# A change to a kernel

A Trainium2 kernel in Tile. Each change is traced through the code before it is run; then its result is given, and at the end why.

## The kernel

This version passes the check below. Parts that the changes do not touch are left out, as marked.

~~~python
import math
from collections import deque
from contextlib import ExitStack
import concourse.bass as bass
import concourse.tile as tile
from concourse import mybir
from concourse.masks import make_identity
from concourse._compat import with_exitstack
F32 = mybir.dt.float32
BF16 = mybir.dt.bfloat16
I32 = mybir.dt.int32
AF = mybir.ActivationFunctionType
ALU = mybir.AluOpType
AX = mybir.AxisListType
PSUM = bass.MemoryType.PSUM
P = 128
D = 128
TPG = 4
GT = TPG * P
LN_EPS = 1e-5
FP4_BLOCK = 16
TIE_DOWN = 1.0 - 2.0**-22
ROUND_HALF = 1.5 * 2.0**22
EXP_BITS = 0x7F800000
MASKED = -1e30
class Steps:
    def __init__(self):
        self.todo = deque()
        self.n = 0
    def add(self, gen):
        self.todo.append(gen)
    def step(self):
        while self.todo:
            try:
                next(self.todo[0])
                return True
            except StopIteration:
                self.todo.popleft()
        return False
    def drain(self):
        while self.step():
            pass
@with_exitstack
def adaln_two_layers(ctx: ExitStack, tc: tile.TileContext, ins, out: bass.AP):
    nc = tc.nc
    X = ins["L0_attn_X"].flatten_outer_dims()
    NTOK = X.shape[0]
    NG = NTOK // GT
    NB = ins["L0_c"].shape[0]
    HID0 = ins["L0_ffn_w_gate"].shape[0]
    HCH = [(c, min(P, HID0 - c)) for c in range(0, HID0, P)]
    NBLK0 = HID0 // FP4_BLOCK
    NEXP = ins["L1_ffn_gate_w"].shape[0]
    ACTIVE = NEXP - 4
    HID1 = ins["L1_ffn_w1"].shape[2]
    NCH = ACTIVE * HID1 // P
    HEADS, G, C = 16, 16, 8
    HPT = P // HEADS
    NPOS = HEADS * G
    SCALE0 = 1.0 / math.sqrt(D)
    SCALE1 = 1.0 / math.sqrt(2.0 * D)
    const = ctx.enter_context(tc.tile_pool(name="const", bufs=1))
    xpool = ctx.enter_context(tc.tile_pool(name="xres", bufs=1))
    ln = ctx.enter_context(tc.tile_pool(name="ln", bufs=3))
    def const_load(name, src, shape):
        t = const.tile(shape, F32, tag=name, name=name)
        nc.sync.dma_start(t, src)
        return t
    mod_in = ctx.enter_context(ExitStack())
    mp = mod_in.enter_context(tc.tile_pool(name="mod", bufs=1))
    mps = mod_in.enter_context(tc.tile_pool(name="modps", bufs=2, space=PSUM))
    def mod_load(name, src, shape):
        t = mp.tile(shape, F32, tag=name, name=name)
        nc.sync.dma_start(t, src)
        return t
    c_sb = [mod_load(f"c{l}", ins[f"L{l}_c"], [NB, D]) for l in range(2)]
    wmod_sb = [mod_load(f"wmod{l}", ins[f"L{l}_wmod"], [D, 6 * D]) for l in range(2)]
    xg = []
    for g in range(NG):
        xg.append(xpool.tile([P, TPG, D], F32, tag=f"x{g}", name=f"x{g}"))
    def load_x(g):
        nc.sync.dma_start(xg[g], X[g * GT : (g + 1) * GT, :].rearrange("(i p) d -> p i d", p=P))
    load_x(0)
# ... lines 84 to 92 left out
    for which in ("gate", "up"):
        t = const.tile([P, len(HCH), D], F32, tag=f"wraw{which}", name=f"wraw{which}")
        for ci, (c0, cn) in enumerate(HCH):
            nc.sync.dma_start(t[:cn, ci, :], ins[f"L0_ffn_w_{which}"][c0 : c0 + cn, :])
        ffn_raw[which] = t
    ffn_raw["down"] = const_load("wrawdown", ins["L0_ffn_w_down"], [D, HID0])
    wqkv = const_load("wqkv", ins["L1_attn_qkv_kernel"], [D, 3 * D])
    bqkv = const_load("bqkv", ins["L1_attn_qkv_bias"][0].partition_broadcast(P), [P, 3 * D])
    ident = const.tile([P, P], F32, tag="ident", name="ident")
    make_identity(nc, ident)
    mhalf = const.tile([P, TPG], F32, tag="mhalf", name="mhalf")
    nc.gpsimd.memset(mhalf, -0.5)
    modT = []
    for l in range(2):
        sc = mp.tile([NB, D], F32, tag=f"sc{l}", name=f"sc{l}")
        nc.scalar.activation(sc, c_sb[l], AF.Silu)
        pt = mps.tile([P, 512], F32, tag="mps", name=f"mps_t{l}")
        nc.tensor.transpose(pt[:, :NB], sc, ident[:NB, :NB])
        scT = mp.tile([D, NB], F32, tag=f"scT{l}", name=f"scT{l}")
        nc.vector.tensor_copy(scT, pt[:, :NB])
        pm = mps.tile([P, 512], F32, tag="mps", name=f"mps_m{l}")
# ... lines 114 to 121 left out
        m = const.tile([D, 6, NB], F32, tag=f"mod{l}", name=f"mod{l}")
# ... lines 123 to 125 left out
        for k in (2, 5):
            mag = mp.tile([D, NB], F32, tag=f"mag{l}{k}", name=f"mag{l}{k}")
            nc.scalar.activation(mag, m[:, k, :], AF.Abs)
            nc.vector.tensor_scalar_max(mag, mag, 0.25)
            sgn = mp.tile([D, NB], F32, tag=f"sgn{l}{k}", name=f"sgn{l}{k}")
# ... lines 131 to 134 left out
    def layernorm(g, tag):
        x = xg[g]
        st = ln.tile([P, TPG, 6], F32, tag="st", name=f"st{tag}{g}")
        mv = ln.tile([P, TPG, 2], F32, tag="mv", name=f"mv{tag}{g}")
        for i in range(TPG):
            nc.vector.bn_stats(st[:, i, :], x[:, i, :])
            nc.vector.bn_aggr(mv[:, i, :], st[:, i, :])
        rstd = ln.tile([P, TPG], F32, tag="rstd", name=f"rstd{tag}{g}")
        nc.vector.tensor_scalar_add(rstd, mv[:, :, 1], LN_EPS)
        nc.gpsimd.tensor_tensor(rstd, rstd, mhalf, ALU.pow)
        xn = ln.tile([P, TPG, D], F32, tag="xn", name=f"xn{tag}{g}")
        for i in range(TPG):
            nc.vector.tensor_scalar(
                xn[:, i, :], x[:, i, :], mv[:, i, 0:1], rstd[:, i : i + 1], ALU.subtract, ALU.mult
            )
        return xn
    def transposed(ps, src):
        for i in range(TPG):
            nc.tensor.transpose(ps[:, i * P : (i + 1) * P], src(i), ident)
    def modulated(dst, ps, mod, k, g):
        for h in range(2):
            b = 2 * g + h
            nc.scalar.activation(
                dst[:, h * 256 : (h + 1) * 256],
                ps[:, h * 256 : (h + 1) * 256],
                AF.Identity,
                bias=mod[:, k, b : b + 1],
                scale=mod[:, k + 1, b : b + 1],
            )
    def gated(dst, src, mod, k, g):
        for h in range(2):
            b = 2 * g + h
            nc.scalar.activation(
                dst[:, h * 256 : (h + 1) * 256],
                src[:, h * 256 : (h + 1) * 256],
                AF.Copy,
                scale=mod[:, k, b : b + 1],
            )
    def spread(ps, col):
        nc.tensor.transpose(ps, col.to_broadcast([D, P]), ident)
    def run(preps, mains):
        for _ in preps(0):
            pass
        for g in range(len(xg)):
            ahead = Steps()
            if g + 1 < len(xg):
                ahead.add(preps(g + 1))
            for _ in mains(g):
                ahead.step()
            ahead.drain()
    with ExitStack() as ph:
        sb2 = ph.enter_context(tc.tile_pool(name="a_sb2", bufs=2))
        sb4 = ph.enter_context(tc.tile_pool(name="a_sb4", bufs=4))
        ps = ph.enter_context(tc.tile_pool(name="a_ps", bufs=4, space=PSUM))
        ps_s = ph.enter_context(tc.tile_pool(name="a_ps_s", bufs=2, space=PSUM))
        ps_t = ph.enter_context(tc.tile_pool(name="a_ps_t", bufs=2, space=PSUM))
        made = {}
        def a_prep(g):
            xn = layernorm(g, "a")
            yield
            pt = ps.tile([P, 512], F32, tag="ps", name=f"a_xt{g}")
            transposed(pt, lambda i: xn[:, i, :])
            hT = sb2.tile([D, GT], F32, tag="hT", name=f"a_hT{g}")
            modulated(hT, pt, modT[0], 0, g)
            yield
            pq = ps.tile([P, 512], F32, tag="ps", name=f"a_pq{g}")
            nc.tensor.matmul(pq, lhsT=wq, rhs=hT, start=True, stop=True)
            qT = sb2.tile([D, GT], F32, tag="qT", name=f"a_qT{g}")
            nc.vector.tensor_scalar_add(qT, pq, bq)
            pk = ps.tile([P, 512], F32, tag="ps", name=f"a_pk{g}")
            nc.tensor.matmul(pk, lhsT=wk, rhs=hT, start=True, stop=True)
            kT = sb2.tile([D, GT], F32, tag="kT", name=f"a_kT{g}")
            nc.scalar.activation(kT, pk, AF.Identity, bias=bk)
            yield
            pv = ps.tile([P, TPG, D], F32, tag="ps", name=f"a_pv{g}")
            for i in range(TPG):
                nc.tensor.matmul(pv[:, i, :], lhsT=hT[:, i * P : (i + 1) * P], rhs=wv, start=True, stop=True)
            v = sb2.tile([P, TPG, D], F32, tag="v", name=f"a_v{g}")
            nc.vector.tensor_tensor(v, pv, bv.unsqueeze(1).to_broadcast([P, TPG, D]), ALU.add)
            made[g] = qT, kT, v
        def a_main(g):
            qT, kT, v = made.pop(g)
            probs = []
            for h in range(2):
                s = ps_s.tile([P, 2, 256], F32, tag="s", name=f"a_s{g}_{h}")
# ... lines 220 to 227 left out
                nm = sb4.tile([P, 2], F32, tag="nm", name=f"a_nm{g}_{h}")
                nc.vector.tensor_reduce(nm, s, AX.X, ALU.max, negate=True)
                nc.vector.tensor_scalar_mul(nm, nm, SCALE0)
                p = sb4.tile([P, 2, 256], F32, tag="p", name=f"a_p{g}_{h}")
                sm = sb4.tile([P, 2], F32, tag="sm", name=f"a_sm{g}_{h}")
# ... lines 233 to 237 left out
                rs = sb4.tile([P, 2], F32, tag="rs", name=f"a_rs{g}_{h}")
# ... lines 239 to 243 left out
            av = ps.tile([P, 512], F32, tag="ps", name=f"a_av{g}")
            for h in range(2):
                pt = ps_t.tile([P, 2, 256], F32, tag="pt", name=f"a_pt{g}_{h}")
# ... lines 247 to 251 left out
                pT = sb4.tile([P, 2, 256], F32, tag="pT", name=f"a_pT{g}_{h}")
# ... lines 253 to 262 left out
            oT = sb2.tile([D, GT], F32, tag="oT", name=f"a_oT{g}")
            gated(oT, av, modT[0], 2, g)
            yield
            po = ps.tile([P, 512], F32, tag="ps", name=f"a_po{g}")
# ... lines 267 to 270 left out
    with ExitStack() as ph:
        wsb = ph.enter_context(tc.tile_pool(name="b_w", bufs=1))
        sb2 = ph.enter_context(tc.tile_pool(name="b_sb2", bufs=2))
        sb3 = ph.enter_context(tc.tile_pool(name="b_sb3", bufs=3))
        ps = ph.enter_context(tc.tile_pool(name="b_ps", bufs=4, space=PSUM))
        ps_g = ph.enter_context(tc.tile_pool(name="b_ps_g", bufs=2, space=PSUM))
        ps_u = ph.enter_context(tc.tile_pool(name="b_ps_u", bufs=2, space=PSUM))
        def fp4(pool, dst, src, n, p, tag, name):
            F = FP4_BLOCK
            sc = pool.tile([p, n], F32, tag=f"sc{tag}", name=f"sc{name}")
            nc.vector.tensor_reduce(sc, src, AX.X, ALU.max, apply_absolute_value=True)
            nc.vector.tensor_scalar(sc, sc, 1.0 / 6.0, 1e-12, ALU.mult, ALU.max)
            r = pool.tile([p, n], F32, tag=f"r{tag}", name=f"r{name}")
            nc.vector.reciprocal(r, sc)
            xn = pool.tile([p, n, F], F32, tag=f"xn{tag}", name=f"qx{name}")
# ... lines 286 to 288 left out
            k = pool.tile([p, n, F], F32, tag=f"k{tag}", name=f"qk{name}")
# ... lines 290 to 295 left out
        for which in ("gate", "up"):
            t = wsb.tile([D, HID0], F32, tag=f"w{which}T", name=f"w{which}T")
            pw = ps.tile([P, 512], F32, tag="ps", name=f"b_pw{which}")
            for ci, (c0, cn) in enumerate(HCH):
                wq4 = wsb.tile([P, D], F32, tag=f"wz{which}{ci}", name=f"wz{which}{ci}")
# ... lines 301 to 305 left out
        wq4 = wsb.tile([P, HID0], F32, tag="wzdown", name="wzdown")
        blocks = lambda a: a.rearrange("p (n f) -> p n f", f=FP4_BLOCK)
        fp4(sb2, blocks(wq4), blocks(ffn_raw["down"]), NBLK0, P, "wd", "wdown")
        wdT = wsb.tile([P, len(HCH), D], F32, tag="wdT", name="wdT")
        for ci, (c0, cn) in enumerate(HCH):
            pw = ps.tile([P, 512], F32, tag="ps", name=f"b_pwd{ci}")
            nc.tensor.transpose(pw[:cn, :D], wq4[:, c0 : c0 + cn], ident)
            nc.scalar.copy(wdT[:cn, ci, :], pw[:cn, :D])
        made, quantised = {}, {}
        def b_prep(g):
            xn = layernorm(g, "b")
            yield
            bc = ps.tile([P, 2, 2, D], F32, tag="ps", name=f"b_bc{g}")
# ... lines 319 to 321 left out
            hm = sb2.tile([P, TPG, D], F32, tag="hm", name=f"b_hm{g}")
# ... lines 323 to 331 left out
            hq = sb2.tile([P, TPG, D], F32, tag="hq", name=f"b_hq{g}")
# ... lines 333 to 335 left out
            pt = ps.tile([P, 512], F32, tag="ps", name=f"b_xt{g}")
            transposed(pt, lambda i: hq[:, i, :])
            hT = sb2.tile([D, GT], F32, tag="hT", name=f"b_hT{g}")
            nc.scalar.copy(hT, pt)
            made[g] = hT
        def b_main(g):
            hT = made.pop(g)
            hh = sb2.tile([P, TPG, HID0], F32, tag="hh", name=f"b_hh{g}")
            for i in range(TPG):
                tok = slice(i * P, (i + 1) * P)
                pg = ps_g.tile([P, 512], F32, tag="g", name=f"b_pg{g}_{i}")
                nc.tensor.matmul(pg[:, :HID0], lhsT=hT[:, tok], rhs=wT["gate"], start=True, stop=True)
                pu = ps_u.tile([P, 512], F32, tag="u", name=f"b_pu{g}_{i}")
                nc.tensor.matmul(pu[:, :HID0], lhsT=hT[:, tok], rhs=wT["up"], start=True, stop=True)
                sl = sb3.tile([P, HID0], F32, tag="sl", name=f"b_sl{g}_{i}")
# ... lines 351 to 353 left out
            hq2 = sb2.tile([P, TPG, HID0], F32, tag="hq2", name=f"b_hq2{g}")
# ... lines 355 to 362 left out
        def b_down(g):
            hq2 = quantised.pop(g)
            hq2T = sb2.tile([P, len(HCH), GT], F32, tag="hq2T", name=f"b_hq2T{g}")
            py = ps.tile([P, 512], F32, tag="ps", name=f"b_py{g}")
            for ci, (c0, cn) in enumerate(HCH):
                pt = ps.tile([P, 512], F32, tag="ps", name=f"b_pt{g}_{ci}")
# ... lines 369 to 375 left out
            oT = sb2.tile([D, GT], F32, tag="oT", name=f"b_oT{g}")
            gated(oT, py, modT[0], 5, g)
            po = ps.tile([P, 512], F32, tag="ps", name=f"b_po{g}")
# ... lines 379 to 383 left out
    dw = ctx.enter_context(tc.tile_pool(name="d_w", bufs=1))
    with ExitStack() as ph:
        one = ph.enter_context(tc.tile_pool(name="c_one", bufs=1))
        sb2 = ph.enter_context(tc.tile_pool(name="c_sb2", bufs=2))
        sb3 = ph.enter_context(tc.tile_pool(name="c_sb3", bufs=3))
        sb4 = ph.enter_context(tc.tile_pool(name="c_sb4", bufs=4))
        ps = ph.enter_context(tc.tile_pool(name="c_ps", bufs=1, space=PSUM))
        ps_s = ph.enter_context(tc.tile_pool(name="c_ps_s", bufs=3, space=PSUM))
        ps_o = ph.enter_context(tc.tile_pool(name="c_ps_o", bufs=1, space=PSUM))
        w1 = dw.tile([D, ACTIVE, HID1], F32, tag="w1", name="w1")
        nc.sync.dma_start(w1, ins["L1_ffn_w1"][:ACTIVE].rearrange("e d h -> d e h"))
        w3 = dw.tile([D, ACTIVE, HID1], F32, tag="w3", name="w3")
        nc.sync.dma_start(w3, ins["L1_ffn_w3"][:ACTIVE].rearrange("e d h -> d e h"))
        w2 = dw.tile([P, NCH, D], F32, tag="w2", name="w2")
        nc.sync.dma_start(
            w2, ins["L1_ffn_w2"][:ACTIVE].flatten_outer_dims().rearrange("(c p) d -> p c d", p=P)
        )
        wr = dw.tile([NEXP, D], F32, tag="wr", name="wr")
        nc.sync.dma_start(wr, ins["L1_ffn_gate_w"])
        L = 32
        R = 8
        NBK = TPG * 4
        NU = TPG * 2
        assert L == 2 * 2 * R and P == G * R == 4 * L
        identb = one.tile([P, P], BF16, tag="identb", name="identb")
        nc.vector.tensor_copy(identb, ident)
        pos = one.tile([P, G, R], F32, tag="pos", name="pos")
        nc.gpsimd.iota(
            pos, pattern=[[1, G], [G, R]], base=0, channel_multiplier=0, allow_small_or_imprecise_dtypes=True
        )
        posf = pos.rearrange("p g r -> p (g r)")
        pw = ps.tile([P, 512], F32, tag="ps", name="c_pos")
        nc.tensor.transpose(pw[:, :P], posf, ident)
        posp = one.tile([P, 1], F32, tag="posp", name="posp")
        nc.vector.tensor_copy(posp, pw[:, 0:1])
        mask_q = one.tile([P, 2, P], BF16, tag="mask_q", name="mask_q")
        mask_k = one.tile([P, 2, P], BF16, tag="mask_k", name="mask_k")
# ... lines 421 to 423 left out
        VS = C + 1
        toks = []
        for i in range(2):
            t = one.tile([P, G, 2, L], F32, tag=f"tok{i}", name=f"tok{i}")
# ... lines 428 to 431 left out
        made, outs = {}, {}
        def c_prep(g):
            xn = layernorm(g, "c")
            yield
            pt = ps.tile([P, 512], F32, tag="ps", name=f"c_xt{g}")
            transposed(pt, lambda i: xn[:, i, :])
            hT = sb2.tile([D, GT], F32, tag="hT", name=f"c_hT{g}")
            modulated(hT, pt, modT[1], 0, g)
            yield
            qkT = sb3.tile([P, 2, NBK, P], F32, tag="qkT", name=f"c_qkT{g}")
            qT, kT = qkT[:, 0, :, :], qkT[:, 1, :, :]
            v = sb3.tile([P, NBK, 4, L], F32, tag="v", name=f"c_v{g}")
            made[g] = qT, kT, v
            for i in range(TPG):
                pq = ps.tile([P, 512], F32, tag="ps", name=f"c_pq{g}_{i}")
                nc.tensor.matmul(
                    pq[:, : 3 * D], lhsT=hT[:, i * P : (i + 1) * P], rhs=wqkv, start=True, stop=True
                )
                split = lambda a: a.rearrange("p (g t c) -> p g t c", g=G, t=3)
                tok = toks[i % 2]
                src, bias = split(pq[:, : 3 * D]), split(bqkv)
                nc.vector.tensor_tensor(tok[:, :, 0, 0:C], src[:, :, 0, :], bias[:, :, 0, :], ALU.add)
                nc.vector.tensor_tensor(
                    tok[:, :, 1, 0 : 2 * VS].rearrange("p g (t c) -> p g t c", t=2)[:, :, :, 0:C],
                    src[:, :, 1:3, :], bias[:, :, 1:3, :], ALU.add,
                )
                for t in range(2):
                    nc.vector.transpose(
                        qkT[:, t, 4 * i : 4 * (i + 1), :].rearrange("p h (g r) -> p g h r", g=G),
                        tok[:, :, t, :],
                    )
                yield
                pt = ps.tile([P, 4, P], F32, tag="ps", name=f"c_pv{g}_{i}")
                for j in range(4):
                    nc.tensor.transpose(pt[:, j, :], kT[:, 4 * i + j, :], ident)
                nc.scalar.copy(v[:, 4 * i : 4 * (i + 1), :, :].rearrange("p j l c -> p j (l c)"), pt)
                yield
        def maxima(u):
            g, n = u
            qT, kT, _ = made[g]
            if n == 0:
                outs["mx", g] = sb2.tile([P, NU, 4, 3], F32, tag="mx", name=f"c_mx{g}")
            mx = outs["mx", g]
            s = [ps_s.tile([P, 2, 512], F32, tag="s", name=f"c_s{g}_{n}_{j}") for j in range(2)]
# ... lines 476 to 500 left out
        def spread_maxima(g):
            mx = outs.pop(("mx", g))
            qT = made[g][0]
            m = sb2.tile([P, 4, NU, 2], F32, tag="m", name=f"c_m{g}")
# ... lines 505 to 507 left out
            pt = ps.tile([P, 512], F32, tag="ps", name=f"c_pm{g}")
            nc.tensor.transpose(pt[: 4 * NBK, :P], m.rearrange("p l n b -> p (l n b)"), ident)
            mT = sb2.tile([4 * NBK, P], F32, tag="mT", name=f"c_mT{g}")
# ... lines 511 to 513 left out
        def probs(u):
            g, n = u
            qT, kT, _ = made[g]
            s = [ps_s.tile([P, 2, 512], F32, tag="s", name=f"c_t{g}_{n}_{j}") for j in range(2)]
# ... lines 518 to 537 left out
            for j in range(2):
                t = sb4.tile([P, 2, 384], F32, tag="p", name=f"c_p{g}_{n}_{j}")
# ... lines 540 to 542 left out
        def values(u, p):
# ... lines 544 to 547 left out
            if e == 0:
                outs["po"] = ps_o.tile([P, 512], F32, tag="po", name=f"c_po{g}_{i}")
# ... lines 550 to 563 left out
            if e == 1:
                if i == 0:
                    outs["o", g] = sb2.tile([P, TPG, G, L], F32, tag="o", name=f"c_o{g}")
# ... lines 567 to 570 left out
        def c_post(g):
            made.pop(g)
            o = outs.pop(("o", g))
            rs = sb2.tile([P, TPG, G], F32, tag="rs", name=f"c_rs{g}")
            nc.vector.reciprocal(rs, o[:, :, :, VS + C])
            a = sb2.tile([P, TPG, D], F32, tag="a", name=f"c_a{g}")
# ... lines 577 to 585 left out
            bc = ps.tile([P, 2, D], F32, tag="ps", name=f"c_bc{g}")
            for h in range(2):
                spread(bc[:, h, :], modT[1][:, 2, 2 * g + h : 2 * g + h + 1])
            per_batch = a.rearrange("p (b i) d -> p b i d", b=2)
            nc.vector.tensor_tensor(
                per_batch, per_batch, bc.unsqueeze(2).to_broadcast([P, 2, TPG // 2, D]), ALU.mult
            )
            nc.gpsimd.tensor_tensor(xg[g], xg[g], a, ALU.add)
        for _ in c_prep(0):
            pass
        LAG = NU + 2
        beside = Steps()
        units = [(g, n) for g in range(NG) for n in range(NU)]
        before = None
        for n in range(len(units) + LAG + 1):
            if n < len(units):
                if n % NU == 0:
                    beside.drain()
# ... lines 604 to 619 left out
    with ExitStack() as ph:
        one = ph.enter_context(tc.tile_pool(name="d_one", bufs=1))
        sb2 = ph.enter_context(tc.tile_pool(name="d_sb2", bufs=2))
        sb4 = ph.enter_context(tc.tile_pool(name="d_sb4", bufs=4))
        ps = ph.enter_context(tc.tile_pool(name="d_ps", bufs=2, space=PSUM))
        ps_g = ph.enter_context(tc.tile_pool(name="d_ps_g", bufs=2, space=PSUM))
        ps_u = ph.enter_context(tc.tile_pool(name="d_ps_u", bufs=2, space=PSUM))
        ps_y = ph.enter_context(tc.tile_pool(name="d_ps_y", bufs=2, space=PSUM))
        E = ACTIVE
        pw = ps.tile([P, 512], F32, tag="ps", name="d_pwr")
        nc.tensor.transpose(pw[:, :NEXP], wr, ident[:NEXP, :NEXP])
        wrT = one.tile([D, NEXP], F32, tag="wrT", name="wrT")
        nc.vector.tensor_copy(wrT, pw[:, :NEXP])
        later = one.tile([P, TPG, E], F32, tag="later", name="later")
        for e in range(E):
            nc.gpsimd.memset(later[:, :, e : e + 1], float(E - 1 - e))
        w1f = w1.rearrange("p e h -> p (e h)")
        w3f = w3.rearrange("p e h -> p (e h)")
        parts = []
        for c in range(NCH):
            lo, hi, here = c * P, (c + 1) * P, []
            while lo < hi:
                e = lo // HID1
                end = min(hi, (e + 1) * HID1)
                here.append((e, lo - c * P, end - c * P, lo == e * HID1, end == (e + 1) * HID1))
                lo = end
            parts.append(here)
        made = {}
        def d_prep(g):
            xn = layernorm(g, "d")
            yield
            pt = ps.tile([P, 512], F32, tag="ps", name=f"d_xt{g}")
            transposed(pt, lambda i: xn[:, i, :])
            hT = sb2.tile([D, GT], F32, tag="hT", name=f"d_hT{g}")
            modulated(hT, pt, modT[1], 3, g)
            yield
            pl = ps.tile([P, TPG, E], F32, tag="ps", name=f"d_pl{g}")
            for i in range(TPG):
                nc.tensor.matmul(
                    pl[:, i, :], lhsT=hT[:, i * P : (i + 1) * P], rhs=wrT[:, :E], start=True, stop=True
                )
            small = lambda n, w: sb2.tile([P, TPG, w], F32, tag=n, name=f"d_{n}{g}")
            per_token = lambda a: a.to_broadcast([P, TPG, E])
            mx, pr, z = small("mx", 1), small("pr", E), small("z", 1)
            nc.vector.tensor_reduce(mx, pl, AX.X, ALU.max)
            nc.vector.tensor_tensor(pr, pl, per_token(mx), ALU.subtract)
            nc.scalar.activation(pr, pr, AF.Exp)
            nc.vector.tensor_reduce(z, pr, AX.X, ALU.add)
            nc.vector.reciprocal(z, z)
            nc.vector.tensor_tensor(pr, pr, per_token(z), ALU.mult)
            yield
            rank = small("rank", E)
            nc.vector.tensor_copy(rank, later)
            for d in range(1, E):
                ge = small(f"ge{d}", E - d)
                nc.vector.tensor_tensor(ge, pr[:, :, : E - d], pr[:, :, d:], ALU.is_ge)
                nc.vector.tensor_tensor(rank[:, :, : E - d], rank[:, :, : E - d], ge, ALU.subtract)
                nc.vector.tensor_tensor(rank[:, :, d:], rank[:, :, d:], ge, ALU.add)
            cw = small("cw", E)
            nc.vector.scalar_tensor_tensor(cw, rank, 1.5, pr, ALU.is_lt, ALU.mult)
            tot = small("tot", 1)
            nc.vector.tensor_reduce(tot, cw, AX.X, ALU.add)
            nc.vector.reciprocal(tot, tot)
            nc.vector.tensor_tensor(cw, cw, per_token(tot), ALU.mult)
            yield
            cwb = sb2.tile([P, E, GT], F32, tag="cwb", name=f"d_cwb{g}")
            for e in range(E):
                pc = ps.tile([P, 512], F32, tag="ps", name=f"d_pc{g}_{e}")
                for i in range(TPG):
                    spread(pc[:, i * P : (i + 1) * P], cw[:, i, e : e + 1])
                nc.scalar.copy(cwb[:, e, :], pc)
                yield
            made[g] = hT, cwb
        def d_main(g):
            hT, cwb = made.pop(g)
            acc = sb2.tile([D, GT], F32, tag="acc", name=f"d_acc{g}")
            y = {}
            def down(c, h):
                for e, r0, r1, first, last in parts[c]:
                    if first:
                        y[e] = ps_y.tile([P, 512], F32, tag="y", name=f"d_y{g}_{e}")
                    nc.tensor.matmul(y[e], lhsT=w2[r0:r1, c, :], rhs=h[r0:r1, :], start=first, stop=last)
                    if last and e == 0:
                        nc.vector.tensor_tensor(acc, y[e], cwb[:, e, :], ALU.mult)
                    elif last:
                        t = sb2.tile([D, GT], F32, tag="wy", name=f"d_wy{g}_{e}")
                        nc.vector.tensor_tensor(t, y[e], cwb[:, e, :], ALU.mult)
                        nc.gpsimd.tensor_tensor(acc, acc, t, ALU.add)
            before = None
            for c in range(NCH):
                pg = ps_g.tile([P, 512], F32, tag="g", name=f"d_pg{g}_{c}")
                nc.tensor.matmul(pg, lhsT=w1f[:, c * P : (c + 1) * P], rhs=hT, start=True, stop=True)
                pu = ps_u.tile([P, 512], F32, tag="u", name=f"d_pu{g}_{c}")
                nc.tensor.matmul(pu, lhsT=w3f[:, c * P : (c + 1) * P], rhs=hT, start=True, stop=True)
                sl = sb4.tile([P, GT], F32, tag="sl", name=f"d_sl{g}_{c}")
                nc.scalar.activation(sl, pg, AF.Silu)
                h = sb4.tile([P, GT], F32, tag="h", name=f"d_h{g}_{c}")
                nc.vector.tensor_tensor(h, sl, pu, ALU.mult)
                if before is not None:
                    down(*before)
                before = c, h
                yield
            down(*before)
            gated(acc, acc, modT[1], 5, g)
            po = ps.tile([P, 512], F32, tag="ps", name=f"d_po{g}")
            transposed(po, lambda i: acc[:, i * P : (i + 1) * P])
            o = sb2.tile([P, TPG, D], F32, tag="o", name=f"d_o{g}")
            nc.vector.tensor_tensor(
                o.rearrange("p i d -> p (i d)"), xg[g].rearrange("p i d -> p (i d)"), po, ALU.add
            )
            nc.sync.dma_start(out[g * GT : (g + 1) * GT, :].rearrange("(i p) d -> p i d", p=P), o)
        run(d_prep, d_main)
_INS = [
    "L0_attn_X", "L0_attn_W_q", "L0_attn_W_k", "L0_attn_W_v", "L0_attn_b_q", "L0_attn_b_k", "L0_attn_b_v",
    "L0_ffn_w_gate", "L0_ffn_w_up", "L0_ffn_w_down", "L0_c", "L0_wmod",
    "L1_attn_qkv_kernel", "L1_attn_qkv_bias", "L1_ffn_gate_w", "L1_ffn_w1", "L1_ffn_w2", "L1_ffn_w3",
    "L1_c", "L1_wmod",
]
def kernel(**inputs):
# ... lines 739 to 745 left out
    for name in _INS:
        a = _np.ascontiguousarray(inputs[name])
        arrays[f"in_{name}_dram"] = a
        args[name] = nc.dram_tensor(
# ... lines 750 to 752 left out
    out = nc.dram_tensor("out_0_dram", shape, _mybir.dt.float32, kind="ExternalOutput").ap()
# ... lines 754 to 758 left out
~~~

## The check

Each version is built for the chip and then run in the instruction-level simulator with its race detector on. The run must end, and the outputs must be finite and agree with the reference within bounds. A version can fail by a data race, a semaphore race, a deadlock, NaN or inf, wrong values, a read of memory that it has not written, or a refusal by the build. The simulator fills memory that was never written with NaN and refuses most reads of bytes that still belong to an earlier tile. Tile gives a tile its slot at its first write; tiles of one tag take their slots in the order in which the code first writes them, while other ready work may be reordered; a deadlock over slots is found when the kernel is built.

## Change 1, to the kernel above

~~~diff
--- before.py
+++ after.py
@@ -9,6 +9,7 @@
 F32 = mybir.dt.float32
 BF16 = mybir.dt.bfloat16
 I32 = mybir.dt.int32
+U32 = mybir.dt.uint32
 AF = mybir.ActivationFunctionType
 ALU = mybir.AluOpType
 AX = mybir.AxisListType
@@ -53,7 +54,15 @@
     NEXP = ins["L1_ffn_gate_w"].shape[0]
     ACTIVE = NEXP - 4
     HID1 = ins["L1_ffn_w1"].shape[2]
-    NCH = ACTIVE * HID1 // P
+    NCH = 2 * HID1 // P
+    PAIRS = [(a, b) for a in range(ACTIVE) for b in range(a + 1, ACTIVE)]
+    NP = len(PAIRS)
+    ST = 256
+    NTILE = (NTOK + NP * (ST - 1)) // ST
+    SPARE = NTILE - NTOK // ST
+    ROWS = NP * NTOK + SPARE * ST
+    TOKEN, WEIGHT, RES, GATE, ROW = D, D + 1, D + 3, 2 * D + 3, 3 * D + 3
+    NONE = 1 << 20
     HEADS, G, C = 16, 16, 8
     HPT = P // HEADS
     NPOS = HEADS * G
@@ -62,6 +71,7 @@
     const = ctx.enter_context(tc.tile_pool(name="const", bufs=1))
     xpool = ctx.enter_context(tc.tile_pool(name="xres", bufs=1))
     ln = ctx.enter_context(tc.tile_pool(name="ln", bufs=3))
+    dram = ctx.enter_context(tc.tile_pool(name="dram", bufs=1, space=bass.MemoryType.DRAM))
     def const_load(name, src, shape):
         t = const.tile(shape, F32, tag=name, name=name)
         nc.sync.dma_start(t, src)
@@ -98,6 +108,15 @@
     ffn_raw["down"] = const_load("wrawdown", ins["L0_ffn_w_down"], [D, HID0])
     wqkv = const_load("wqkv", ins["L1_attn_qkv_kernel"], [D, 3 * D])
     bqkv = const_load("bqkv", ins["L1_attn_qkv_bias"][0].partition_broadcast(P), [P, 3 * D])
+    slots = dram.tile([ROWS, ROW], F32, name="slots")
+    empty = const.tile([P, RES], F32, tag="empty", name="empty")
+    nc.gpsimd.memset(empty, 0.0)
+    nc.gpsimd.memset(empty[:, TOKEN : TOKEN + 1].bitcast(I32), NONE)
+    per = ROWS // P
+    assert ROWS % P == 0
+    nc.sync.dma_start(
+        slots.rearrange("(p n) c -> p n c", p=P)[:, :, 0:RES], empty.unsqueeze(1).to_broadcast([P, per, RES])
+    )
     ident = const.tile([P, P], F32, tag="ident", name="ident")
     make_identity(nc, ident)
     mhalf = const.tile([P, TPG], F32, tag="mhalf", name="mhalf")
@@ -390,16 +409,29 @@
         ps = ph.enter_context(tc.tile_pool(name="c_ps", bufs=1, space=PSUM))
         ps_s = ph.enter_context(tc.tile_pool(name="c_ps_s", bufs=3, space=PSUM))
         ps_o = ph.enter_context(tc.tile_pool(name="c_ps_o", bufs=1, space=PSUM))
-        w1 = dw.tile([D, ACTIVE, HID1], F32, tag="w1", name="w1")
-        nc.sync.dma_start(w1, ins["L1_ffn_w1"][:ACTIVE].rearrange("e d h -> d e h"))
-        w3 = dw.tile([D, ACTIVE, HID1], F32, tag="w3", name="w3")
-        nc.sync.dma_start(w3, ins["L1_ffn_w3"][:ACTIVE].rearrange("e d h -> d e h"))
-        w2 = dw.tile([P, NCH, D], F32, tag="w2", name="w2")
-        nc.sync.dma_start(
-            w2, ins["L1_ffn_w2"][:ACTIVE].flatten_outer_dims().rearrange("(c p) d -> p c d", p=P)
-        )
         wr = dw.tile([NEXP, D], F32, tag="wr", name="wr")
         nc.sync.dma_start(wr, ins["L1_ffn_gate_w"])
+        pw = ps.tile([P, 512], F32, tag="ps", name="d_pwr")
+        nc.tensor.transpose(pw[:, :NEXP], wr, ident[:NEXP, :NEXP])
+        wrT = one.tile([D, NEXP], F32, tag="wrT", name="wrT")
+        nc.vector.tensor_copy(wrT, pw[:, :NEXP])
+        E = ACTIVE
+        later = one.tile([P, TPG, E], F32, tag="later", name="later")
+        for e in range(E):
+            nc.gpsimd.memset(later[:, :, e : e + 1], float(E - 1 - e))
+        nxt = dw.tile([P, NP], F32, tag="nxt", name="nxt")
+        for n in range(NP):
+            nc.gpsimd.memset(nxt[:, n : n + 1], float(n * NTOK))
+        before_f = one.tile([P, P], F32, tag="before_f", name="before_f")
+        nc.gpsimd.memset(before_f, 1.0)
+        nc.gpsimd.affine_select(
+            out=before_f, in_=before_f, compare_op=ALU.is_gt, fill=0.0, base=0,
+            pattern=[[1, P]], channel_multiplier=-1,
+        )
+        before_b = one.tile([P, P], BF16, tag="before_b", name="before_b")
+        nc.vector.tensor_copy(before_b, before_f)
+        ones_b = one.tile([P, P], BF16, tag="ones_b", name="ones_b")
+        nc.gpsimd.memset(ones_b, 1.0)
         L = 32
         R = 8
         NBK = TPG * 4
@@ -591,6 +623,110 @@
                 per_batch, per_batch, bc.unsqueeze(2).to_broadcast([P, 2, TPG // 2, D]), ALU.mult
             )
             nc.gpsimd.tensor_tensor(xg[g], xg[g], a, ALU.add)
+            yield
+            yield from route(g)
+        def route(g):
+            xn = layernorm(g, "d")
+            rows = sb2.tile([P, TPG, ROW], F32, tag="rows", name=f"d_rows{g}")
+            nc.gpsimd.iota(
+                rows[:, :, TOKEN : TOKEN + 1].bitcast(I32), pattern=[[P, TPG], [0, 1]], base=g * GT,
+                channel_multiplier=1,
+            )
+            nc.gpsimd.tensor_copy(rows[:, :, RES : RES + D], xg[g])
+            yield
+            bc = ps.tile([P, 2, 2, D], F32, tag="ps", name=f"d_bc{g}")
+            for h in range(2):
+                for k in range(2):
+                    spread(bc[:, h, k, :], modT[1][:, 4 - k, 2 * g + h : 2 * g + h + 1])
+            hm = rows[:, :, 0:D]
+            per_batch = lambda a: a.rearrange("p (b i) d -> p b i d", b=2)
+            for k, op in ((0, ALU.mult), (1, ALU.add)):
+                nc.vector.tensor_tensor(
+                    per_batch(hm),
+                    per_batch(xn if k == 0 else hm),
+                    bc[:, :, k, :].unsqueeze(2).to_broadcast([P, 2, TPG // 2, D]),
+                    op,
+                )
+            yield
+            bc = ps.tile([P, 2, D], F32, tag="ps", name=f"d_gb{g}")
+            for h in range(2):
+                spread(bc[:, h, :], modT[1][:, 5, 2 * g + h : 2 * g + h + 1])
+            nc.scalar.copy(
+                per_batch(rows[:, :, GATE : GATE + D]), bc.unsqueeze(2).to_broadcast([P, 2, TPG // 2, D])
+            )
+            yield
+            pt = ps.tile([P, 512], F32, tag="ps", name=f"d_xt{g}")
+            transposed(pt, lambda i: rows[:, i, 0:D])
+            hT = sb2.tile([D, GT], F32, tag="hT", name=f"d_hT{g}")
+            nc.scalar.copy(hT, pt)
+            yield
+            pl = ps.tile([P, TPG, E], F32, tag="ps", name=f"d_pl{g}")
+            for i in range(TPG):
+                nc.tensor.matmul(
+                    pl[:, i, :], lhsT=hT[:, i * P : (i + 1) * P], rhs=wrT[:, :E], start=True, stop=True
+                )
+            small = lambda n, w, t=F32: sb2.tile([P, TPG, w], t, tag=n, name=f"d_{n}{g}")
+            per_token = lambda a: a.to_broadcast([P, TPG, E])
+            mx, pr, z = small("mxr", 1), small("pr", E), small("z", 1)
+            nc.vector.tensor_reduce(mx, pl, AX.X, ALU.max)
+            nc.vector.tensor_tensor(pr, pl, per_token(mx), ALU.subtract)
+            nc.scalar.activation(pr, pr, AF.Exp)
+            yield
+            nc.vector.tensor_reduce(z, pr, AX.X, ALU.add)
+            nc.vector.reciprocal(z, z)
+            nc.vector.tensor_tensor(pr, pr, per_token(z), ALU.mult)
+            rank = small("rank", E)
+            nc.vector.tensor_copy(rank, later)
+            for d in range(1, E):
+                ge = small(f"ge{d}", E - d)
+                nc.vector.tensor_tensor(ge, pr[:, :, : E - d], pr[:, :, d:], ALU.is_ge)
+                nc.vector.tensor_tensor(rank[:, :, : E - d], rank[:, :, : E - d], ge, ALU.subtract)
+                nc.vector.tensor_tensor(rank[:, :, d:], rank[:, :, d:], ge, ALU.add)
+            sel = small("sel", E)
+            nc.vector.tensor_scalar(sel, rank, 1.5, None, ALU.is_lt)
+            cw = small("cw", E)
+            nc.vector.tensor_tensor(cw, sel, pr, ALU.mult)
+            tot = small("tot", 1)
+            nc.vector.tensor_reduce(tot, cw, AX.X, ALU.add)
+            nc.vector.reciprocal(tot, tot)
+            nc.vector.tensor_tensor(cw, cw, per_token(tot), ALU.mult)
+            yield
+            pair, wa, wb = small("pair", NP), small("wa", NP), small("wb", NP)
+            n = 0
+            for e in range(E - 1):
+                m = E - 1 - e
+                to = slice(n, n + m)
+                first = lambda a: a[:, :, e : e + 1].to_broadcast([P, TPG, m])
+                nc.vector.tensor_tensor(pair[:, :, to], sel[:, :, e + 1 :], first(sel), ALU.mult)
+                nc.vector.tensor_tensor(wa[:, :, to], pair[:, :, to], first(cw), ALU.mult)
+                nc.vector.tensor_tensor(wb[:, :, to], pair[:, :, to], cw[:, :, e + 1 :], ALU.mult)
+                n += m
+            for k, w in enumerate((wa, wb)):
+                nc.vector.tensor_reduce(rows[:, :, WEIGHT + k : WEIGHT + k + 1], w, AX.X, ALU.add)
+            pairb = small("pairb", NP, BF16)
+            nc.vector.tensor_copy(pairb, pair)
+            sums = sb2.tile([P, TPG + 1, NP], BF16, tag="sums", name=f"d_sums{g}")
+            nc.vector.memset(sums[:, 0, :], 0.0)
+            for i in range(TPG):
+                nc.vector.tensor_tensor(sums[:, i + 1, :], sums[:, i, :], pairb[:, i, :], ALU.add)
+            pn = ps.tile([P, TPG + 1, NP], F32, tag="ps", name=f"d_pn{g}")
+            flat = lambda a: a.rearrange("p i n -> p (i n)")
+            nc.tensor.matmul(flat(pn), lhsT=ones_b, rhs=flat(sums), start=True, stop=False)
+            nc.tensor.matmul(flat(pn[:, :TPG, :]), lhsT=before_b, rhs=flat(pairb), start=False, stop=True)
+            at = sb2.tile([P, TPG + 1, NP], F32, tag="at", name=f"d_at{g}")
+            nc.vector.tensor_tensor(at, pn, nxt.unsqueeze(1).to_broadcast([P, TPG + 1, NP]), ALU.add)
+            nc.vector.tensor_copy(nxt, at[:, TPG, :])
+            nc.vector.tensor_tensor(wa, at[:, :TPG, :], pair, ALU.mult)
+            where = small("where", 1)
+            nc.vector.tensor_reduce(where, wa, AX.X, ALU.add)
+            index = small("index", 1, U32)
+            nc.vector.tensor_copy(index, where)
+            yield
+            for i in range(TPG):
+                nc.gpsimd.indirect_dma_start(
+                    slots[:, :], bass.IndirectOffsetOnAxis(ap=index[:, i, :], axis=0), rows[:, i, :], None
+                )
+                yield
         for _ in c_prep(0):
             pass
         LAG = NU + 2
@@ -624,17 +760,49 @@
         ps = ph.enter_context(tc.tile_pool(name="d_ps", bufs=2, space=PSUM))
         ps_g = ph.enter_context(tc.tile_pool(name="d_ps_g", bufs=2, space=PSUM))
         ps_u = ph.enter_context(tc.tile_pool(name="d_ps_u", bufs=2, space=PSUM))
-        ps_y = ph.enter_context(tc.tile_pool(name="d_ps_y", bufs=2, space=PSUM))
-        E = ACTIVE
-        pw = ps.tile([P, 512], F32, tag="ps", name="d_pwr")
-        nc.tensor.transpose(pw[:, :NEXP], wr, ident[:NEXP, :NEXP])
-        wrT = one.tile([D, NEXP], F32, tag="wrT", name="wrT")
-        nc.vector.tensor_copy(wrT, pw[:, :NEXP])
-        later = one.tile([P, TPG, E], F32, tag="later", name="later")
-        for e in range(E):
-            nc.gpsimd.memset(later[:, :, e : e + 1], float(E - 1 - e))
-        w1f = w1.rearrange("p e h -> p (e h)")
-        w3f = w3.rearrange("p e h -> p (e h)")
+        ps_y = ph.enter_context(tc.tile_pool(name="d_ps_y", bufs=1, space=PSUM))
+        steps = {}
+        for k, of in ((0, 0), (1, 1)):
+            steps[k] = [PAIRS[n][of] - PAIRS[n - 1][of] for n in range(1, NP)]
+        coef = one.tile([1, 3, NP - 1], F32, tag="coef", name="coef")
+        for k in range(2):
+            for n in range(NP - 1):
+                nc.gpsimd.memset(coef[:, 1 + k, n : n + 1], float(steps[k][n]))
+        number = one.tile([1, NTILE], F32, tag="number", name="number")
+        nc.gpsimd.iota(
+            number, pattern=[[1, NTILE]], base=0, channel_multiplier=0, allow_small_or_imprecise_dtypes=True
+        )
+        base = one.tile([1, NP], F32, tag="base", name="base")
+        for n in range(NP):
+            nc.gpsimd.memset(base[:, n : n + 1], float(n * NTOK - (ST - 1)))
+        full = one.tile([1, NP], F32, tag="full", name="full")
+        nc.vector.tensor_tensor(full, nxt[0:1, :], base, ALU.subtract)
+        fulli = one.tile([1, NP], I32, tag="fulli", name="fulli")
+        nc.vector.tensor_copy(fulli, full)
+        nc.vector.tensor_scalar(fulli, fulli, ST.bit_length() - 1, None, ALU.arith_shift_right)
+        nc.vector.tensor_copy(full, fulli)
+        begin = one.tile([1, NP - 1], F32, tag="begin", name="begin")
+        nc.vector.tensor_copy(begin[:, 0:1], full[:, 0:1])
+        for n in range(1, NP - 1):
+            nc.vector.tensor_tensor(begin[:, n : n + 1], begin[:, n - 1 : n], full[:, n : n + 1], ALU.add)
+        nc.vector.tensor_scalar(coef[:, 0, :], full[:, : NP - 1], float(-ST), float(NTOK), ALU.mult, ALU.add)
+        past = one.tile([1, NTILE, NP - 1], F32, tag="past", name="past")
+        nc.vector.tensor_tensor(
+            past, number.unsqueeze(2).to_broadcast([1, NTILE, NP - 1]),
+            begin.unsqueeze(1).to_broadcast([1, NTILE, NP - 1]), ALU.is_ge,
+        )
+        told = one.tile([1, NTILE, 3], F32, tag="told", name="told")
+        for k in range(3):
+            part = one.tile([1, NTILE, NP - 1], F32, tag=f"part{k}", name=f"part{k}")
+            nc.vector.tensor_tensor(
+                part, past, coef[:, k, :].unsqueeze(1).to_broadcast([1, NTILE, NP - 1]), ALU.mult
+            )
+            nc.vector.tensor_reduce(told[:, :, k : k + 1], part, AX.X, ALU.add)
+        nc.vector.tensor_scalar(number, number, float(ST), None, ALU.mult)
+        nc.vector.tensor_tensor(told[:, :, 0], told[:, :, 0], number, ALU.add)
+        nc.vector.tensor_scalar(told[:, :, 2], told[:, :, 2], 1.0, None, ALU.add)
+        toldi = one.tile([1, NTILE, 3], I32, tag="toldi", name="toldi")
+        nc.vector.tensor_copy(toldi, told)
         parts = []
         for c in range(NCH):
             lo, hi, here = c * P, (c + 1) * P, []
@@ -644,91 +812,101 @@
                 here.append((e, lo - c * P, end - c * P, lo == e * HID1, end == (e + 1) * HID1))
                 lo = end
             parts.append(here)
-        made = {}
-        def d_prep(g):
-            xn = layernorm(g, "d")
-            yield
-            pt = ps.tile([P, 512], F32, tag="ps", name=f"d_xt{g}")
-            transposed(pt, lambda i: xn[:, i, :])
-            hT = sb2.tile([D, GT], F32, tag="hT", name=f"d_hT{g}")
-            modulated(hT, pt, modT[1], 3, g)
-            yield
-            pl = ps.tile([P, TPG, E], F32, tag="ps", name=f"d_pl{g}")
-            for i in range(TPG):
-                nc.tensor.matmul(
-                    pl[:, i, :], lhsT=hT[:, i * P : (i + 1) * P], rhs=wrT[:, :E], start=True, stop=True
-                )
-            small = lambda n, w: sb2.tile([P, TPG, w], F32, tag=n, name=f"d_{n}{g}")
-            per_token = lambda a: a.to_broadcast([P, TPG, E])
-            mx, pr, z = small("mx", 1), small("pr", E), small("z", 1)
-            nc.vector.tensor_reduce(mx, pl, AX.X, ALU.max)
-            nc.vector.tensor_tensor(pr, pl, per_token(mx), ALU.subtract)
-            nc.scalar.activation(pr, pr, AF.Exp)
-            nc.vector.tensor_reduce(z, pr, AX.X, ALU.add)
-            nc.vector.reciprocal(z, z)
-            nc.vector.tensor_tensor(pr, pr, per_token(z), ALU.mult)
-            yield
-            rank = small("rank", E)
-            nc.vector.tensor_copy(rank, later)
-            for d in range(1, E):
-                ge = small(f"ge{d}", E - d)
-                nc.vector.tensor_tensor(ge, pr[:, :, : E - d], pr[:, :, d:], ALU.is_ge)
-                nc.vector.tensor_tensor(rank[:, :, : E - d], rank[:, :, : E - d], ge, ALU.subtract)
-                nc.vector.tensor_tensor(rank[:, :, d:], rank[:, :, d:], ge, ALU.add)
-            cw = small("cw", E)
-            nc.vector.scalar_tensor_tensor(cw, rank, 1.5, pr, ALU.is_lt, ALU.mult)
-            tot = small("tot", 1)
-            nc.vector.tensor_reduce(tot, cw, AX.X, ALU.add)
-            nc.vector.reciprocal(tot, tot)
-            nc.vector.tensor_tensor(cw, cw, per_token(tot), ALU.mult)
-            yield
-            cwb = sb2.tile([P, E, GT], F32, tag="cwb", name=f"d_cwb{g}")
-            for e in range(E):
-                pc = ps.tile([P, 512], F32, tag="ps", name=f"d_pc{g}_{e}")
-                for i in range(TPG):
-                    spread(pc[:, i * P : (i + 1) * P], cw[:, i, e : e + 1])
-                nc.scalar.copy(cwb[:, e, :], pc)
-                yield
-            made[g] = hT, cwb
-        def d_main(g):
-            hT, cwb = made.pop(g)
-            acc = sb2.tile([D, GT], F32, tag="acc", name=f"d_acc{g}")
-            y = {}
-            def down(c, h):
-                for e, r0, r1, first, last in parts[c]:
-                    if first:
-                        y[e] = ps_y.tile([P, 512], F32, tag="y", name=f"d_y{g}_{e}")
-                    nc.tensor.matmul(y[e], lhsT=w2[r0:r1, c, :], rhs=h[r0:r1, :], start=first, stop=last)
-                    if last and e == 0:
-                        nc.vector.tensor_tensor(acc, y[e], cwb[:, e, :], ALU.mult)
-                    elif last:
-                        t = sb2.tile([D, GT], F32, tag="wy", name=f"d_wy{g}_{e}")
-                        nc.vector.tensor_tensor(t, y[e], cwb[:, e, :], ALU.mult)
-                        nc.gpsimd.tensor_tensor(acc, acc, t, ALU.add)
+        w1d, w3d, w2d = ins["L1_ffn_w1"], ins["L1_ffn_w3"], ins["L1_ffn_w2"].flatten_outer_dims()
+        SP = mybir.EngineType.SP
+        never = "made on the chip from counts of tokens, within these bounds for any counts"
+        def value(n, k, most):
+            return nc.values_load(
+                toldi[0:1, n, k : k + 1], engines=[SP], min_val=0, max_val=most,
+                skip_runtime_bounds_check_because=never,
+            )
+        made, outs = {}, {}
+        def load(n):
+            r = value(n, 0, ROWS - ST)
+            sl = sb2.tile([P, ST // P, ROW], F32, tag="slot", name=f"d_slot{n}")
+            nc.sync.dma_start(sl, slots[bass.ds(r, ST), :].rearrange("(b p) c -> p b c", p=P))
+            wg = sb2.tile([D, 2 * HID1], F32, tag="wg", name=f"d_wg{n}")
+            wu = sb2.tile([D, 2 * HID1], F32, tag="wu", name=f"d_wu{n}")
+            wd = sb2.tile([P, NCH, D], F32, tag="wd", name=f"d_wd{n}")
+            ex = [value(n, 1 + k, ACTIVE - 1) for k in range(2)]
+            for dst, src in ((wg, w1d), (wu, w3d)):
+                for k in range(2):
+                    nc.sync.dma_start(
+                        dst[:, k * HID1 : (k + 1) * HID1],
+                        src[bass.ds(ex[k], 1), :, :].rearrange("e d h -> (e d) h"),
+                    )
+            for k in range(2):
+                lo, end = k * HID1, (k + 1) * HID1
+                while lo < end:
+                    r0 = lo % P
+                    hi = min(end, lo + P - r0) if r0 or end - lo < P else lo + (end - lo) // P * P
+                    of = w2d[bass.ds(ex[k] * HID1 + (lo - k * HID1), hi - lo), :]
+                    if hi - lo > P:
+                        nc.sync.dma_start(wd[:, lo // P : hi // P, :], of.rearrange("(c p) d -> p c d", p=P))
+                    else:
+                        nc.sync.dma_start(wd[r0 : r0 + hi - lo, lo // P, :], of)
+                    lo = hi
+            made[n] = sl, wg, wu, wd
+        def turn(n):
+            sl = made[n][0]
+            pt = ps.tile([P, ST], F32, tag="ps", name=f"d_st{n}")
+            for b in range(ST // P):
+                nc.tensor.transpose(pt[:, b * P : (b + 1) * P], sl[:, b, 0:D], ident)
+            hT = sb2.tile([D, ST], F32, tag="sT", name=f"d_sT{n}")
+            nc.vector.tensor_copy(hT, pt)
+            outs[n] = hT
+        def tile_of(n):
+            sl, wg, wu, wd = made.pop(n)
+            hT = outs.pop(n)
+            y = [ps_y.tile([P, ST // P, D], F32, tag=f"y{k}", name=f"d_y{n}_{k}") for k in range(2)]
+            def down(cs, h):
+                for j, c in enumerate(cs):
+                    for k, r0, r1, first, last in parts[c]:
+                        for b in range(ST // P):
+                            nc.tensor.matmul(
+                                y[k][:, b, :], lhsT=h[r0:r1, j, b * P : (b + 1) * P], rhs=wd[r0:r1, c, :],
+                                start=first and b == 0, stop=last and b == ST // P - 1,
+                            )
             before = None
-            for c in range(NCH):
-                pg = ps_g.tile([P, 512], F32, tag="g", name=f"d_pg{g}_{c}")
-                nc.tensor.matmul(pg, lhsT=w1f[:, c * P : (c + 1) * P], rhs=hT, start=True, stop=True)
-                pu = ps_u.tile([P, 512], F32, tag="u", name=f"d_pu{g}_{c}")
-                nc.tensor.matmul(pu, lhsT=w3f[:, c * P : (c + 1) * P], rhs=hT, start=True, stop=True)
-                sl = sb4.tile([P, GT], F32, tag="sl", name=f"d_sl{g}_{c}")
-                nc.scalar.activation(sl, pg, AF.Silu)
-                h = sb4.tile([P, GT], F32, tag="h", name=f"d_h{g}_{c}")
-                nc.vector.tensor_tensor(h, sl, pu, ALU.mult)
+            for c0 in range(0, NCH, 2):
+                cs = range(c0, min(c0 + 2, NCH))
+                m = len(cs)
+                pg = ps_g.tile([P, 2, ST], F32, tag="g", name=f"d_pg{n}_{c0}")
+                pu = ps_u.tile([P, 2, ST], F32, tag="u", name=f"d_pu{n}_{c0}")
+                for to, w in ((pg, wg), (pu, wu)):
+                    for j, c in enumerate(cs):
+                        nc.tensor.matmul(
+                            to[:, j, :], lhsT=w[:, c * P : (c + 1) * P], rhs=hT, start=True, stop=True
+                        )
+                act = sb4.tile([P, 2, ST], F32, tag="act", name=f"d_act{n}_{c0}")
+                nc.scalar.activation(act[:, :m, :], pg[:, :m, :], AF.Silu)
+                h = sb4.tile([P, 2, ST], F32, tag="h", name=f"d_h{n}_{c0}")
+                nc.vector.tensor_tensor(h[:, :m, :], act[:, :m, :], pu[:, :m, :], ALU.mult)
                 if before is not None:
                     down(*before)
-                before = c, h
-                yield
+                elif n + 1 < NTILE:
+                    turn(n + 1)
+                before = cs, h
             down(*before)
-            gated(acc, acc, modT[1], 5, g)
-            po = ps.tile([P, 512], F32, tag="ps", name=f"d_po{g}")
-            transposed(po, lambda i: acc[:, i * P : (i + 1) * P])
-            o = sb2.tile([P, TPG, D], F32, tag="o", name=f"d_o{g}")
-            nc.vector.tensor_tensor(
-                o.rearrange("p i d -> p (i d)"), xg[g].rearrange("p i d -> p (i d)"), po, ALU.add
-            )
-            nc.sync.dma_start(out[g * GT : (g + 1) * GT, :].rearrange("(i p) d -> p i d", p=P), o)
-        run(d_prep, d_main)
+            if n + 2 < NTILE:
+                load(n + 2)
+            o = sb2.tile([P, ST // P, D], F32, tag="o", name=f"d_o{n}")
+            for b in range(ST // P):
+                weight = lambda k: sl[:, b, WEIGHT + k : WEIGHT + k + 1]
+                nc.vector.tensor_scalar(o[:, b, :], y[0][:, b, :], weight(0), None, ALU.mult)
+                nc.vector.scalar_tensor_tensor(o[:, b, :], y[1][:, b, :], weight(1), o[:, b, :], ALU.mult, ALU.add)
+            nc.gpsimd.tensor_tensor(o, o, sl[:, :, GATE : GATE + D], ALU.mult)
+            nc.gpsimd.tensor_tensor(o, o, sl[:, :, RES : RES + D], ALU.add)
+            for b in range(ST // P):
+                nc.gpsimd.indirect_dma_start(
+                    out, bass.IndirectOffsetOnAxis(ap=sl[:, b, TOKEN : TOKEN + 1].bitcast(U32), axis=0),
+                    o[:, b, :], None, bounds_check=NTOK - 1, oob_is_err=False,
+                )
+        load(0)
+        load(1)
+        turn(0)
+        for n in range(NTILE):
+            tile_of(n)
 _INS = [
     "L0_attn_X", "L0_attn_W_q", "L0_attn_W_k", "L0_attn_W_v", "L0_attn_b_q", "L0_attn_b_k", "L0_attn_b_v",
     "L0_ffn_w_gate", "L0_ffn_w_up", "L0_ffn_w_down", "L0_c", "L0_wmod",
~~~

### Trace

1. Hunks, in order.
- `U32` added.
- `NCH` becomes `2*HID1//P`. New constants: `PAIRS`, `NP`, `ST=256`, `NTILE`, `SPARE`, `ROWS`, `NONE`, and columns TOKEN=128, WEIGHT=129, RES=131, GATE=259, ROW=387.
- DRAM pool `dram`.
- `slots [ROWS,387]` in DRAM; SBUF `empty [128,131]` broadcast by one sync DMA into columns 0:131.
- Phase c: w1/w3/w2 loads removed. `d_pwr` (tag ps, bufs 1), `wrT`, `later`, `nxt`, `before_f/b`, `ones_b` added.
- `c_post` gains `yield` and `yield from route(g)`. `route` fills `rows` and indirect-scatters into `slots`.
- Phase d: `ps_y` bufs 1; `coef`…`toldi` tables added.
- `d_prep`/`d_main` replaced by `load`, `turn`, `tile_of` with register-offset DMAs, tags y0/y1, and a scatter to `out`.

2. Is `c_post` driven as a generator? Its caller sits in lines 604 to 619, which are left out and which the diff does not touch. A plain call would now execute nothing. `beside = Steps()` and `beside.drain()` are printed, and lines 577 to 585 of `c_post` are unseen. No verdict rests on this.

3. Who writes `slots` before phase d reads it? The fill is `slots.rearrange("(p n) c -> p n c", p=P)[:, :, 0:RES]`, so every row gets columns 0..130: zeros, with TOKEN=2^20. Columns 131..386 (RES, GATE) are written only by `indirect_dma_start(slots[:, :], ..., rows[:, i, :])`, for the NTOK rows that hold a token. All other rows keep 256 columns that nothing writes.

4. What does `load(n)` read? `slots[bass.ds(r, ST), :]` takes 256 rows at all 387 columns.
- `NTILE*ST = NTOK + SPARE*ST` when NTOK is a multiple of 512.
- SPARE = floor(255·NP/256) = NP−1 for NP from 1 to 256.
- With two chosen experts out of a larger ACTIVE, NP ≥ 3 and SPARE ≥ 2.
- So at least 512 of the loaded rows are padding, whatever the routing.
- Those rows bring never-written DRAM, NaN in the simulator, into `sl[:, :, 131:387]`.

5. Where does that NaN go?
- `turn` reads only `sl[:, b, 0:D]`, which is zeros. Then Silu(0)·0 = 0, y = 0, and weights 0 give `o` = 0.
- `nc.gpsimd.tensor_tensor(o, o, sl[:, :, GATE : GATE + D], ALU.mult)` gives 0·NaN = NaN, and the RES add keeps it.
- The scatter uses TOKEN = 1048576 > NTOK−1 with `bounds_check=NTOK - 1, oob_is_err=False`, so by those argument names the padding rows are dropped and `out` stays finite.
- NaN is therefore certain on the way: first in the destination of the load DMA, then in two GpSimd results. It arises from a read of unwritten bytes. These bytes belong to `slots` itself and not to an earlier tile, so the refusal of stale bytes does not apply. The NaN fill does apply.

6. Routing arithmetic, for token (p,i) of group g.
- `sums[:, i]` holds the pair indicators of tiles before i. The values are at most 4, exact in bf16.
- `ones_b` sums them over partitions with start=True across all (TPG+1)·NP columns.
- `before_b` adds over the first TPG·NP columns. The Trainium skill, "PSUM — Partial Sum Buffer", states that a matmul without the first flag adds where the bit is set, and the first matmul set those bits.
- `before_f[k,j]` = (j−k > 0) counts the partitions k < j, so positions are unique.
- `nxt` starts at n·NTOK and takes `at[:, TPG, :]`, the running total, equal on all partitions.
- `rank` is a permutation, so exactly one `pair` entry is 1 and `where` < NP·NTOK. Indices inside one scatter are distinct.

7. Is every column of `rows` written?
- 0:128 by the modulation, with scale k=4 and shift k=3, matching `modulated(..., 3, g)`.
- 128 by iota, g·512 + i·128 + p, matching `(i p) d`.
- 129 and 130 by the reduces, 131:259 by the copy of `xg[g]`, and 259:387 by the ScalarE copy.
- All 387 columns are covered before the scatter.

8. Tile tables.
- `full` = (count + 255) >> 8, and `begin` is its prefix sum.
- For tile t in pair m, the row is 256t + Σ_{n<m}(NTOK − 256·full[n]) = m·NTOK + 256(t − begin[m−1]).
- First tile: row 0 if pair 0 holds tokens. An empty pair is skipped because two `past` entries switch together.
- The last tile with all tokens in pair 0 has row (NP−1)·NTOK + 256(NTILE−1) − NTOK, below ROWS−ST.
- With all tokens in the last pair it has row (NP−1)·NTOK + NTOK + 256·SPARE − 256 = ROWS−ST, exactly the bound.
- Experts: steps summed from PAIRS[0] = (0,1), with +1 on column 2. The offsets stay in range.

9. PSUM in phase d: ps 2 + g 2 + u 2 + y0 1 + y1 1 = 8 banks. `y[k]` is 1 KiB in its own bank. Only `first and b == 0` starts a group, and the b=1 columns then find cleared bits and overwrite, which is the disjoint-column idiom of that same skill page. If `parts` cuts a chunk, rows 0:r go to y0 and r:128 to y1, in different banks. Two row tiles meeting in one bank depends on HID1, which is not printed.

10. Slot cycle? Tags slot, wg, wu, wd have bufs 2.
- `load(n+2)` is written before the epilogue of `tile_of(n)`, which still reads `sl(n)`.
- The DMA sits on the sync queue, while the readers are on VectorE and GpSimd.
- Those readers need y(n) and a slot of `o`, freed by the scatter of n−2. None of them waits on `load(n+2)`.
- `turn(n+2)` comes later, inside `tile_of(n+1)`. The wait resolves.
- In `route`, tag `hT` is shared with `c_prep` at bufs 2, each tile read only by its own generator. Each `ps` tile has its reader written before the next `yield`. The interleaving itself is in the left-out lines.

11. Ordering of DRAM writes. `slots` is a pool tile, so fill, scatters and loads are tracked accesses of one tile. The scatters to `out` all name the whole of `out`, which is not a pool tile. The Trainium skill, "DMA: Bandwidth & Descriptors", says one queue does not order two DMAs. The rows actually written are disjoint, since each token occupies one slot row. A race report remains possible, though no byte is written twice.

12. Legality and space.
- GpSimd touches only SBUF.
- The indirect DMAs are on GpSimd, and the plain loads on sync cast nothing.
- The bf16 `sums` add is an elementwise operation, not a reduction.
- The fill has 128 partitions × `per` runs of 524 B, so 8·`per` descriptors per engine, small unless ROWS exceeds 10^6.
- Phase c gains `rows` at 2×6192 B and loses w1/w3/w2. The total cannot be formed without HID1.
- On `values_load` and its arguments the Trainium skill does not say.

13. Weighing. The one defect certain on every schedule is in steps 3 to 5: columns 131:387 of padding rows are never written, are loaded by `load`, and yield NaN in `sl` and `o`. It is met at the first `load` whose range includes padding, after the build and phase c. The bounds check would keep it out of `out`, so a pass is possible if only the final output is inspected. A build refusal, a slot cycle in the unseen loop, or a race on `out` are possible but not shown. The forecast is NaN turning up on the way, with a report of an unwritten read as the nearest alternative.

Verdict before the run: it produces NaN or inf (chance of passing: 33 in 100).

### Result

The version produced NaN or inf.

~~~text
NonfiniteError: slots_138 has 13056 nan elements, 13.178294573643413%
~~~

## Trying a fix

Steps 3 and 4 found this fault. The loaded slice of `slots` holds 256·387 = 99072 elements; 13056 is 13.178% of them and equals 51·256: 51 padding rows, each lacking columns 131:387. The fill must cover all `ROW` columns of every slot.

~~~diff
--- before.py
+++ after.py
@@ -110,5 +110,5 @@
     bqkv = const_load("bqkv", ins["L1_attn_qkv_bias"][0].partition_broadcast(P), [P, 3 * D])
     slots = dram.tile([ROWS, ROW], F32, name="slots")
-    empty = const.tile([P, RES], F32, tag="empty", name="empty")
+    empty = const.tile([P, ROW], F32, tag="empty", name="empty")
     nc.gpsimd.memset(empty, 0.0)
     nc.gpsimd.memset(empty[:, TOKEN : TOKEN + 1].bitcast(I32), NONE)
@@ -116,5 +116,5 @@
     assert ROWS % P == 0
     nc.sync.dma_start(
-        slots.rearrange("(p n) c -> p n c", p=P)[:, :, 0:RES], empty.unsqueeze(1).to_broadcast([P, per, RES])
+        slots.rearrange("(p n) c -> p n c", p=P), empty.unsqueeze(1).to_broadcast([P, per, ROW])
     )
     ident = const.tile([P, P], F32, tag="ident", name="ident")
~~~

Every row of `slots` now starts with finite values in all 387 columns, so padding gives zero gate and residual, while `NONE` still drops it at the scatter. `empty` grows from 524 to 1548 bytes per partition, 1 KiB more for the whole kernel. Tile orders the fill before the scatters. The failed run reached a load, so the build passed; the scatters to `out` remain the main doubt. Chance of passing: 77 in 100.

The patched version passed the check.

The run confirms the widened fill: no NaN is reported and the outputs agree. It removes the unwritten read, since every column that `load` reads is now written first, and no order is added. By the code it only quiets the check: the added columns matter only in padding rows, which the scatter to `out` drops with or without the fill, so the rows written to `out` are the same. It gives up 1 KiB per partition in `const` for the whole kernel and a larger fill DMA. The scatters to `out` drew no report in this run; the patched version was not run on a chip.

## Why change 1 failed

The rule comes from the check and the message: memory that was never written is NaN, and a DMA whose source holds NaN stops the run, whether or not its data reaches `out`. The kernel before the change had no `slots`; each group took its activations from SBUF tiles that were written whole.

By the code, the unwritten columns enter only elementwise operations on padding rows, whose TOKEN = `NONE` exceeds `bounds_check=NTOK - 1`, so on a chip they would likely not reach `out`.

The trace in hindsight. Steps 3 and 4 decided it: columns 131:387 of padding rows are unwritten and loaded.

Step 5 is false in "first in the destination of the load DMA": the message names the source, `slots_138`, so the run stopped before the two GpSimd results. Step 4 says the same with "into `sl[:, :, 131:387]`", and step 13 with "yield NaN in `sl` and `o`".

Step 4's "NP ≥ 3" rested on an unprinted shape, and steps 2 and 10 rested on left-out lines.

The written rows in the slice settle step 2: `route` ran. The build accepted the kernel, which closes the doubts about refusal and a slot cycle. Step 13's doubt that only `out` is inspected is settled: intermediates are checked too. The scatters to `out` of step 11 stand unchanged in the patched version, with no race reported.

To carry over. When a change adds a DRAM staging table that a scatter fills only in part and fixed-size tiles read back, compare the rows and columns of the initial fill with the full extent of the read. Under this check, every column that is loaded from a padding row must have been written, even if the row's results are dropped later.
